# A change to a kernel

A Trainium2 kernel in Tile. Each change is traced through the code before it is run; then its result is given, and at the end why.

## The inputs

From the reference program:

~~~python
kernel_name = 'mk_gnn_ffn_d4_gnn_r16_d9afd5'
~~~

The reference program's inputs, by name, type and shape:

~~~text
x: float32 [625, 512]
src: int32 [20000]
dst: int32 [20000]
edge_type_32: int32 [20000]
edge_weight: float32 [20000]
edge_weight1: float32 [20000, 1]
L0_gnn_weight: float32 [8, 512, 512]
L0_gnn_bias: float32 [512]
L0_ffn_Wg: float32 [512, 16]
L0_ffn_bg: float32 [16]
L0_ffn_We: float32 [16, 512, 512]
L0_ffn_be: float32 [16, 512]
L1_gnn_W_conv: float32 [512, 128]
L1_gnn_b_conv: float32 [128]
L1_gnn_W_lin: float32 [128, 512]
L1_gnn_b_lin: float32 [512]
L1_ffn_gate_weight: float32 [1, 512, 8]
L1_ffn_experts: float32 [8, 512, 512]
L2_gnn_bases: float32 [8, 512, 512]
L2_gnn_w_comp: float32 [32, 8]
L2_gnn_h_bias: float32 [512]
L2_ffn_W_ih: float32 [4, 2048, 512]
L2_ffn_W_hh: float32 [4, 2048, 512]
L2_ffn_b_ih: float32 [4, 2048]
L2_ffn_b_hh: float32 [4, 2048]
L2_ffn_W_sel: float32 [4, 1536]
L2_ffn_b_sel: float32 [4]
L3_gnn_W1: float32 [512, 1024]
L3_gnn_att_src1: float32 [4, 256]
L3_gnn_att_dst1: float32 [4, 256]
L3_gnn_b1: float32 [1024]
L3_gnn_W2: float32 [1024, 1024]
L3_gnn_att_src2: float32 [4, 256]
L3_gnn_att_dst2: float32 [4, 256]
L3_gnn_b2: float32 [1024]
L3_gnn_fcW: float32 [1024, 512]
L3_gnn_fcb: float32 [512]
L3_ffn_r_w1: float32 [512, 128]
L3_ffn_r_b1: float32 [128]
L3_ffn_r_w2: float32 [128, 3]
L3_ffn_r_b2: float32 [3]
L3_ffn_wq0: float32 [512, 512]
L3_ffn_wk0: float32 [512, 512]
L3_ffn_wv0: float32 [512, 512]
L3_ffn_wo0: float32 [512, 512]
L3_ffn_wq1: float32 [512, 512]
L3_ffn_wk1: float32 [512, 256]
L3_ffn_wv1: float32 [512, 256]
L3_ffn_wo1: float32 [512, 512]
L3_ffn_wq2: float32 [512, 512]
L3_ffn_wk2: float32 [512, 64]
L3_ffn_wv2: float32 [512, 64]
L3_ffn_wo2: float32 [512, 512]
~~~

## The kernel

This version passes the check below. Parts that the changes do not touch are left out, as marked.

~~~python
from contextlib import ExitStack
import concourse.bass as bass
import concourse.tile as tile
from concourse import mybir
from concourse._compat import with_exitstack
from concourse.masks import make_identity
F32 = mybir.dt.float32
F16 = mybir.dt.float16
BF16 = mybir.dt.bfloat16
I32 = mybir.dt.int32
U32 = mybir.dt.uint32
AF = mybir.ActivationFunctionType
ALU = mybir.AluOpType
AX = mybir.AxisListType
PSUM = bass.MemoryType.PSUM
DRAM = bass.MemoryType.DRAM
N = 625
D = 512
E = 20000
P = 125
NT = N // P
DC = D // 128
EC = E // P
SPLIT = ((0, 512), (512, N))
class _Kernel:
    def __init__(self, tc, a, out):
        self.tc, self.nc, self.a, self.out = tc, tc.nc, a, out
    def row_bcast(self, ap, n, parts=P):
        return bass.AP(tensor=ap.tensor, offset=ap.offset, ap=[[0, parts], [1, n]])
    def layer_norm(self, pool):
        nc, x = self.nc, self.x
        st = pool.tile([P, NT, 6], F32, name="ln_st")
        mv = pool.tile([P, NT, 2], F32, name="ln_mv")
        rs = pool.tile([P, NT], F32, name="ln_rs")
        xn = pool.tile([P, NT, D], F32, name="ln_x")
# ... lines 36 to 46 left out
    def transpose_nodes(self, src, dst, psum):
        nc = self.nc
        for t in range(NT):
            ps = psum.tile([128, DC, P], F32, name="tr_ps")
            for c in range(DC):
                nc.tensor.transpose(ps[:, c, :], src[:, t, c * 128 : (c + 1) * 128], self.ident[:P, :P])
            nc.vector.tensor_copy(dst[:, :, t * P : (t + 1) * P], ps)
    def setup(self, ctx):
        tc, nc, a = self.tc, self.nc, self.a
        const = self.const = ctx.enter_context(tc.tile_pool(name="const", bufs=1))
        self.dram = ctx.enter_context(tc.tile_pool(name="dram", bufs=1, space=DRAM))
        self.x = const.tile([P, NT, D], F32, name="x")
        nc.sync.dma_start(self.x, a["x"].rearrange("(t p) c -> p t c", p=P))
        self.ident = const.tile([128, 128], F32, name="ident")
        make_identity(nc, self.ident)
        self.eps = const.tile([P, 1], F32, name="eps")
        nc.vector.memset(self.eps, 1e-5)
        self.ones = const.tile([128, 128], F32, name="ones")
        nc.vector.memset(self.ones, 1.0)
        self.iota = const.tile([P, N], F16, name="iota")
        nc.gpsimd.iota(self.iota, pattern=[[1, N]], base=0, channel_multiplier=0,
                       allow_small_or_imprecise_dtypes=True)
        self.node = const.tile([P, NT], F32, name="node")
        nc.gpsimd.iota(self.node, pattern=[[P, NT]], base=0, channel_multiplier=1,
                       allow_small_or_imprecise_dtypes=True)
        self.graph()
    def graph(self):
        tc, nc, a, const = self.tc, self.nc, self.a, self.const
        def edges(name, key, dtype):
            e = const.tile([P, EC], dtype, name=name)
            nc.sync.dma_start(e, a[key].rearrange("(p c) -> p c", p=P))
            return e
# ... lines 79 to 83 left out
        self.src = const.tile([P, EC], F32, name="src_f")
        self.dst = const.tile([P, EC], F32, name="dst_f")
        nc.vector.tensor_copy(self.src, self.src_i)
        nc.vector.tensor_copy(self.dst, dst_i)
        self.count = const.tile([P, NT, N], F32, name="count")
        self.deg_w = const.tile([P, NT], F32, name="deg_w")
        with tc.tile_pool(name="graph", bufs=1) as pool, tc.tile_pool(
            name="onehot", bufs=4
        ) as oh, tc.tile_pool(name="graph_ps", bufs=1, space=PSUM) as psum:
            w3 = pool.tile([P, EC, 3], BF16, name="w3")
            rest = pool.tile([P, EC], F32, name="w_rest")
# ... lines 95 to 99 left out
            R = N - 512
            main = [psum.tile([P, 512], F32, name=f"cnt{t}") for t in range(NT)]
            side = [psum.tile([P, 512], F32, name=f"cnt_side{i}") for i in range(2)]
# ... lines 103 to 106 left out
            for c in range(EC):
                s1 = oh.tile([P, N], BF16, name="src_1h")
                d1 = oh.tile([P, N], BF16, name="dst_1h")
# ... lines 110 to 123 left out
    def gather_sum(self, table, width, index, weight, finish):
        tc, nc = self.tc, self.nc
        with tc.tile_pool(name="gather", bufs=6) as gp, tc.tile_pool(
            name="wonehot", bufs=4
        ) as oh, tc.tile_pool(name="gather_ps", bufs=1, space=PSUM) as psum:
            acc = [psum.tile([P, 512], F32, name=f"acc{t}") for t in range(NT)]
            for c in range(EC):
                m = gp.tile([P, width], F32, name="msg")
# ... lines 132 to 135 left out
                w1 = oh.tile([P, N], F32, name="dst_w")
# ... lines 137 to 143 left out
    def bias_row(self, pool, key, name="bias"):
        b = pool.tile([P, D], F32, name=name)
        self.nc.sync.dma_start(b, self.row_bcast(self.a[key], D))
        return b
    def inv_sqrt(self, pool, deg, name):
        nc = self.nc
        shape = list(deg.shape)
        r = pool.tile(shape, F32, name=name)
        pos = pool.tile(shape, F32, name=name + "_pos")
        nc.vector.tensor_scalar(r, deg, 1e-30, None, op0=ALU.max)
        nc.scalar.activation(r, r, AF.Sqrt)
        nc.vector.reciprocal(r, r)
        nc.vector.tensor_scalar(pos, deg, 0.0, None, op0=ALU.is_gt)
        nc.vector.tensor_mul(r, r, pos)
        return r
    def store(self):
        self.nc.sync.dma_start(self.out.rearrange("(t p) c -> p t c", p=P), self.x)
    def l0_gnn(self):
        tc, nc, a, x = self.tc, self.nc, self.a, self.x
        K = 8
        with ExitStack() as ctx:
            pool = ctx.enter_context(tc.tile_pool(name="ch", bufs=1))
            wp = ctx.enter_context(tc.tile_pool(name="ch_w", bufs=2))
            tp = ctx.enter_context(tc.tile_pool(name="ch_t", bufs=3))
            xn = self.layer_norm(pool)
            bias = self.bias_row(pool, "L0_gnn_bias")
            lap = pool.tile([P, NT, N], F32, name="lap")
            with tc.tile_pool(name="ch_deg", bufs=1) as dp, tc.tile_pool(
                name="ch_deg_ps", bufs=1, space=PSUM
            ) as psum:
                col = psum.tile([P, NT], F32, name="deg_col")
                row = psum.tile([P, 1024], F32, name="deg_row")
# ... lines 176 to 191 left out
            psum = ctx.enter_context(tc.tile_pool(name="ch_ps", bufs=1, space=PSUM))
            acc = [psum.tile([P, D], F32, name=f"ch_acc{t}") for t in range(NT)]
            prev, cur = None, xn
            for k in range(K):
                w = wp.tile([128, DC, D], F32, name="ch_wk")
                nc.sync.dma_start(w, a["L0_gnn_weight"][k].rearrange("(c p) o -> p c o", p=128))
                if k:
                    nxt = tp.tile([P, NT, D], F32, name="ch_x")
                    for t in range(NT):
                        ps = psum.tile([P, D], F32, name="ch_l", bufs=2)
# ... lines 202 to 211 left out
                xT = wp.tile([128, DC, N], F32, name="ch_xT")
                for t in range(NT):
                    ps = psum.tile([128, DC, P], F32, name="ch_tr")
# ... lines 215 to 225 left out
    def l0_ffn(self):
        tc, nc, a, x = self.tc, self.nc, self.a, self.x
        NE = 16
        with tc.tile_pool(name="sw", bufs=1) as pool, tc.tile_pool(
            name="sw_ps", bufs=2, space=PSUM
        ) as psum, tc.tile_pool(name="sw_ps1", bufs=1, space=PSUM) as ps1:
            wg = pool.tile([128, DC, NE], F32, name="wg")
            nc.sync.dma_start(wg, a["L0_ffn_Wg"].rearrange("(c p) e -> p c e", p=128))
            bg = pool.tile([1, NE], F32, name="bg")
            nc.sync.dma_start(bg, a["L0_ffn_bg"].rearrange("(o e) -> o e", o=1))
            xn = self.layer_norm(pool)
            mean = pool.tile([128, DC], F32, name="mean")
            pm = ps1.tile([128, DC], F32, name="mean_ps")
# ... lines 239 to 243 left out
            pl = ps1.tile([1, NE], F32, name="gate_ps")
            for c in range(DC):
                nc.tensor.matmul(pl, mean[:, c : c + 1], wg[:, c, :], start=c == 0, stop=c == DC - 1)
            sc = pool.tile([1, NE], F32, name="scores")
            st = pool.tile([1, 4], F32, name="sm")
# ... lines 249 to 253 left out
            mx = pool.tile([1, 8], F32, name="mx")
            ix = pool.tile([1, 8], U32, name="ix")
            nc.vector.max_with_indices(mx, ix, sc)
            e = nc.sync.value_load(ix[0:1, 0:1], min_val=0, max_val=NE - 1)
            w = pool.tile([128, DC, D], F32, name="we")
# ... lines 259 to 261 left out
            b = pool.tile([1, D], F32, name="be")
            nc.sync.dma_start(b, a["L0_ffn_be"][bass.ds(e, 1), :])
            pg = ps1.tile([P, 1], F32, name="gate_col")
            nc.tensor.matmul(pg, self.ones[:1, :P], mx[:, 0:1], start=True, stop=True)
            gate = pool.tile([P, 1], F32, name="gate")
            nc.vector.tensor_copy(gate, pg)
            xT = pool.tile([128, DC, N], F32, name="xT")
            self.transpose_nodes(xn, xT, psum)
            for t in range(NT):
                ps = psum.tile([P, D], F32, name="y_ps")
                for c in range(DC):
                    nc.tensor.matmul(ps, xT[:, c, t * P : (t + 1) * P], w[:, c, :],
                                     start=c == 0, stop=False)
                nc.tensor.matmul(ps, self.ones[:1, :P], b, start=False, stop=True)
                nc.vector.scalar_tensor_tensor(x[:, t, :], ps, gate, x[:, t, :],
                                               op0=ALU.mult, op1=ALU.add)
    def l1_gnn(self):
        tc, nc, a, x = self.tc, self.nc, self.a, self.x
        H = 128
        with tc.tile_pool(name="gc", bufs=1) as pool:
            wc = pool.tile([128, DC, H], F32, name="wc")
            nc.sync.dma_start(wc, a["L1_gnn_W_conv"].rearrange("(c p) h -> p c h", p=128))
            wl = pool.tile([H, D], F32, name="wl")
            nc.sync.dma_start(wl, a["L1_gnn_W_lin"])
            bc = pool.tile([P, H], F32, name="bc")
            nc.sync.dma_start(bc, self.row_bcast(a["L1_gnn_b_conv"], H))
            bias = self.bias_row(pool, "L1_gnn_b_lin")
            table = self.dram.tile([N, H], F32, name="conv_table")
            xn = self.layer_norm(pool)
            deg = pool.tile([P, NT], F32, name="deg")
            nc.vector.tensor_scalar_add(deg, self.deg_w, 1.0)
            dinv = self.inv_sqrt(pool, deg, "dinv")
            h = pool.tile([P, NT, H], F32, name="h")
            agg = pool.tile([P, NT, H], F32, name="agg")
            with tc.tile_pool(name="gc_ps", bufs=2, space=PSUM) as psum:
                xT = pool.tile([128, DC, N], F32, name="xT")
                self.transpose_nodes(xn, xT, psum)
                for t in range(NT):
                    ps = psum.tile([P, H], F32, name="h_ps")
# ... lines 301 to 305 left out
            def finish(t, ps):
                nc.vector.tensor_add(agg[:, t, :], ps, h[:, t, :])
                nc.vector.scalar_tensor_tensor(agg[:, t, :], agg[:, t, :], dinv[:, t : t + 1], bc,
                                               op0=ALU.mult, op1=ALU.add)
            self.gather_sum(table, H, self.src_i, self.ew, finish)
            with tc.tile_pool(name="gc_ps2", bufs=2, space=PSUM) as psum, tc.tile_pool(
                name="gc2", bufs=2
            ) as p2:
                for t in range(NT):
                    pt = psum.tile([H, P], F32, name="aggT_ps")
                    nc.tensor.transpose(pt, agg[:, t, :], self.ident[:P, :P])
                    aT = p2.tile([H, P], F32, name="aggT")
                    nc.scalar.copy(aT, pt)
                    ps = psum.tile([P, D], F32, name="lin_ps")
                    nc.tensor.matmul(ps, aT, wl, start=True, stop=True)
                    nc.vector.tensor_add(x[:, t, :], x[:, t, :], bias)
                    nc.vector.tensor_add(x[:, t, :], ps, x[:, t, :])
    def l1_ffn(self):
        tc, nc, a, x = self.tc, self.nc, self.a, self.x
        NE, ITERS = 8, 8
        M = N // NE
        with ExitStack() as ctx:
            pool = ctx.enter_context(tc.tile_pool(name="ec", bufs=1))
            p2 = ctx.enter_context(tc.tile_pool(name="ec2", bufs=2))
            psum = ctx.enter_context(tc.tile_pool(name="ec_ps", bufs=2, space=PSUM))
            gw = pool.tile([128, DC, NE], F32, name="gw")
            nc.sync.dma_start(gw, a["L1_ffn_gate_weight"].rearrange("h (c p) e -> p (h c) e", p=128))
            xn = self.layer_norm(pool)
            xT = pool.tile([128, DC, N], F32, name="xT")
            self.transpose_nodes(xn, xT, psum)
            g = pool.tile([P, NT, NE], F32, name="gates")
            for t in range(NT):
                ps = psum.tile([P, NE], F32, name="small_ps")
# ... lines 339 to 342 left out
            for _ in range(ITERS):
                ps = psum.tile([P, NE], F32, name="small_ps")
                for t in range(NT):
                    nc.tensor.matmul(ps, self.ones[:P, :P], g[:, t, :], start=t == 0, stop=t == NT - 1)
                rc = p2.tile([P, NE], F32, name="rc")
                nc.vector.reciprocal(rc, ps)
                nc.vector.tensor_mul(g, g, rc[:, None, :].to_broadcast([P, NT, NE]))
                rr = p2.tile([P, NT], F32, name="rr")
# ... lines 351 to 353 left out
            before = pool.tile([P, NT, N], BF16, name="before")
            for t in range(NT):
                nc.vector.tensor_scalar(before[:, t, :], self.iota, self.node[:, t : t + 1], None,
                                        op0=ALU.is_lt)
            gt = pool.tile([P, NT, NE], F32, name="greater")
            eq = pool.tile([P, NT, NE], F32, name="equal")
            scratch = pool.tile([P, N], BF16, name="scratch")
            for e in range(NE):
                pr = psum.tile([P, 1024], F32, name="row_ps", bufs=1)
# ... lines 363 to 366 left out
                row = p2.tile([P, N], F32, name="row")
# ... lines 368 to 376 left out
            sel = pool.tile([P, NT, NE], F32, name="sel")
            nc.vector.tensor_scalar(sel, gt, float(M), None, op0=ALU.is_lt)
            free = pool.tile([P, NT, NE], F32, name="free")
            nc.vector.tensor_scalar(free, sel, -1.0, 1.0, op0=ALU.mult, op1=ALU.add)
            for e in range(NE - 2, -1, -1):
                nc.vector.tensor_mul(sel[:, :, e], sel[:, :, e], free[:, :, e + 1])
                nc.vector.tensor_mul(free[:, :, e], free[:, :, e], free[:, :, e + 1])
            nc.vector.tensor_mul(sel, sel, g)
            for e in range(NE):
                w = p2.tile([128, DC, D], F32, name="expert")
                nc.sync.dma_start(w, a["L1_ffn_experts"][e].rearrange("(c p) o -> p c o", p=128))
                for t in range(NT):
                    ps = psum.tile([P, D], F32, name="y_ps")
# ... lines 390 to 394 left out
    def l2_gnn(self):
        tc, nc, a, x = self.tc, self.nc, self.a, self.x
        R, NB = 32, 8
        table = self.dram.tile([R * N, D], F32, name="rel_table")
        with tc.tile_pool(name="rg", bufs=1) as pool, tc.tile_pool(name="rg2", bufs=2) as p2:
            bases = pool.tile([128, NB, DC, D], F32, name="bases")
            for b in range(NB):
                nc.sync.dma_start(bases[:, b], a["L2_gnn_bases"][b].rearrange("(c p) o -> p c o", p=128))
            wc = pool.tile([128, R, NB], F32, name="w_comp")
# ... lines 404 to 407 left out
            with tc.tile_pool(name="rg_ps", bufs=2, space=PSUM) as psum:
                xn = self.layer_norm(pool)
                xT = pool.tile([128, DC, N], F32, name="xT")
                self.transpose_nodes(xn, xT, psum)
                for r in range(R):
                    w = p2.tile([128, DC, D], F32, name="w_rel")
# ... lines 414 to 420 left out
                    h = p2.tile([P, NT, D], F32, name="h_rel")
                    for t in range(NT):
                        ps = psum.tile([P, D], F32, name="h_ps")
# ... lines 424 to 430 left out
        with tc.tile_pool(name="rs", bufs=1) as pool:
            bias = self.bias_row(pool, "L2_gnn_h_bias")
            row = pool.tile([P, EC], F32, name="row_f")
            idx = pool.tile([P, EC], I32, name="row_i")
# ... lines 435 to 437 left out
            def finish(t, ps):
                nc.vector.tensor_add(x[:, t, :], x[:, t, :], bias)
                nc.vector.tensor_add(x[:, t, :], ps, x[:, t, :])
            self.gather_sum(table, D, idx, self.ew1, finish)
    def l2_ffn(self):
        tc, nc, a, x = self.tc, self.nc, self.a, self.x
        S, G, ROW = 4, 8192, 2052
        with ExitStack() as ctx:
            wpool = ctx.enter_context(tc.tile_pool(name="whh", bufs=1))
            whh = wpool.tile([128, S, DC, DC, D], F32, name="whh")
            for s in range(S):
                for j in range(DC):
                    rows = a["L2_ffn_W_hh"][s, j].rearrange("(b n) (j g) -> n b j g", n=32, g=D)
                    for b in range(DC):
                        nc.sync.dma_start(whh[32 * j : 32 * j + 32, s, b, :, 0:256], rows[:, b, :, 256:512])
                        nc.sync.dma_start(whh[32 * j : 32 * j + 32, s, b, :, 256:512], rows[:, b, :, 0:256])
            wsel = wpool.tile([128, DC, S], F32, name="wsel")
            nc.sync.dma_start(
                wsel, a["L2_ffn_W_sel"][2 * D : 3 * D, :].rearrange("(k p) s -> p k s", p=128)
            )
            wrep = wpool.tile([128, 2, 128], F32, name="wrep")
            nc.vector.memset(wrep, 1.0)
            wt = a["L2_ffn_W_sel"].tensor
            for j in range(DC):
                for v in range(2):
                    lo = 32 * j + S * (1 - v)
                    nc.scalar.dma_start(
                        wrep[lo : lo + S, v, :],
                        bass.AP(tensor=wt, offset=a["L2_ffn_W_sel"].offset + (v * D + j * 128) * S,
                                ap=[[1, S], [S, 128]]),
                    )
            gxp = self.dram.tile([N, DC, 3, ROW], BF16, name="gxp")
            hs = self.dram.tile([N, D], F32, name="hs")
            guesses = self.dram.tile([1, N], U32, name="guesses")
            with ExitStack() as gin:
                pool = gin.enter_context(tc.tile_pool(name="gin", bufs=1))
                psum = gin.enter_context(tc.tile_pool(name="gin_ps", bufs=2, space=PSUM))
                xT = pool.tile([128, DC, N], F32, name="xT")
                with tc.tile_pool(name="gin_ln", bufs=1) as lp:
                    self.transpose_nodes(self.layer_norm(lp), xT, psum)
                p2 = gin.enter_context(tc.tile_pool(name="gin2", bufs=2))
                bsel = pool.tile([P, S], F32, name="bsel")
                nc.sync.dma_start(bsel, self.row_bcast(a["L2_ffn_b_sel"], S))
                def summands(out, value, shape):
                    rest = p2.tile([P] + shape, F32, name="rest_%d" % len(shape))
                    nc.scalar.copy(out[:, 0], value)
                    nc.gpsimd.tensor_sub(rest, value, out[:, 0])
                    nc.scalar.copy(out[:, 1], rest)
                    nc.vector.tensor_sub(out[:, 2], rest, out[:, 1])
                xls = pool.tile([P, NT, S], F32, name="xls")
                xl3 = pool.tile([P, 3, NT, S], BF16, name="xl3")
                for t in range(NT):
                    ps = psum.tile([P, S], F32, name="xl_ps")
# ... lines 491 to 495 left out
                top = pool.tile([P, NT], F32, name="top")
                less = pool.tile([P, NT, S], F32, name="less")
                pred = pool.tile([P, NT], F32, name="pred")
                pred_i = pool.tile([P, NT], U32, name="pred_i")
                nc.vector.tensor_reduce(top, xls, axis=AX.X, op=ALU.max)
                nc.vector.tensor_tensor(less, xls, top[:, :, None].to_broadcast([P, NT, S]), op=ALU.is_lt)
                for s in (1, 0):
                    nc.vector.scalar_tensor_tensor(pred, less[:, :, 2] if s else pred, 1.0, less[:, :, s],
                                                   op0=ALU.add, op1=ALU.mult)
                nc.vector.tensor_copy(pred_i, pred)
                nc.scalar.dma_start(guesses.rearrange("o (t p) -> p (o t)", p=P), pred_i)
                for t in range(NT):
                    for j in range(DC):
                        nc.scalar.dma_start(gxp[t * P : (t + 1) * P, j, :, 4 * D :], xl3[:, :, t, :])
                wih = a["L2_ffn_W_ih"].rearrange("(k p) g -> p k g", p=128)
                for c in range(G // D):
                    cs = slice(c * D, (c + 1) * D)
                    off, j, s0 = (256, 0)[c // 8], c // 2 % 4, c % 2 * 2
                    w = p2.tile([128, DC, D], F32, name="wih")
                    nc.sync.dma_start(w, wih[:, :, cs])
                    b1 = p2.tile([P, D], F32, name="bih")
                    b2 = p2.tile([P, D], F32, name="bhh")
# ... lines 518 to 520 left out
                    for t in range(NT):
                        ps = psum.tile([P, D], F32, name="gx_ps")
                        o = p2.tile([P, D], F32, name="gxo")
                        o3 = p2.tile([P, 3, D], BF16, name="gxo3")
# ... lines 525 to 529 left out
                        for s in range(2):
                            at = (s0 + s) * D + off
                            nc.sync.dma_start(gxp[t * P : (t + 1) * P, j, :, at : at + 256],
                                              o3[:, :, s * 256 : (s + 1) * 256])
            self.recurrence(ctx, whh, wrep, gxp, hs, guesses)
            pool = ctx.enter_context(tc.tile_pool(name="hsb", bufs=2))
            for t in range(NT):
                hsb = pool.tile([P, D], F32, name="hsb")
                nc.sync.dma_start(hsb, hs[t * P : (t + 1) * P, :])
                nc.vector.tensor_add(x[:, t, :], x[:, t, :], hsb)
    def recurrence(self, ctx, whh, wrep, gxp, hs, guesses):
        tc, nc = self.tc, self.nc
        S, ROW, HB, CP = 4, 2052, 5, 8
        PE, DVE, ACT, SP = nc.tensor, nc.vector, nc.scalar, nc.sync
        st = ctx.enter_context(tc.tile_pool(name="cell", bufs=1))
        psum = ctx.enter_context(tc.tile_pool(name="cell_ps", bufs=1, space=PSUM))
        f = lambda name, *shape: st.tile([128, *shape], F32, name=name)
        c, cf, iw, ig, so, tg, tcn, hw, hT = (
            f(n, 128) for n in ("c", "cf", "iw", "ig", "so", "tg", "tcn", "hw", "hT")
        )
        sif, pa, hb = f("sif", 256), f("pa", 2), f("hb", 2 * HB, 128)
        mx = st.tile([1, 8], F32, name="mx")
        ix = st.tile([1, 8], U32, name="ix")
        guess = st.tile([1, N], U32, name="guess")
        nc.scalar.dma_start(guess, guesses)
        gs = st.tile([128, ROW], BF16, name="gs")
        pick = st.tile([128, 128], BF16, name="pick")
        hot = st.tile([128, D], BF16, name="hot")
        quarter = f("quarter", DC)
        three = st.tile([128, 1], BF16, name="three")
        sets = f("sets", 2, S)
        IF = psum.tile([128, D], F32, name="gate_if")
        G = psum.tile([128, D], F32, name="gate_g")
        O = psum.tile([128, D], F32, name="gate_o")
        lg = psum.tile([1, D], F32, name="logits")
        idle = psum.tile([128, D], F32, name="idle")
# ... lines 566 to 570 left out
        )
        nc.vector.tensor_copy(three, quarter[:, 0:1])
        for v in range(2):
            nc.vector.tensor_reduce(
                sets[:, v], self.ident.rearrange("p (j r) -> p r j", r=32)[:, S * v : S * v + S, :],
                axis=AX.X, op=ALU.add,
            )
        nc.vector.memset(gs, 0.0)
        nc.vector.memset(hot, 1.0)
        nc.vector.memset(c, 0.0)
        nc.vector.memset(lg[:, :8], -3.0e38)
        sem = lambda n: tc.alloc_semaphore("cell_" + n)
        s_gx, s_free, s_if, s_g, s_o, s_lg, s_act, s_c, s_v, s_h, s_hw, s_ix, s_t, s_o0, s_o1 = (
            sem(n) for n in "gx free if g o lg act c v h hw ix t out0 out1".split()
        )
        s_out = (s_o0, s_o1)
        banks = ((IF, 256, D, s_if), (G, 128, 256, s_g), (O, 0, 128, s_o))
        def after(ins, s, value):
            return ins.wait_op(s, value, "sem-ge")
        def inputs(s, last):
            for out, lo, hi, done in banks:
                m = PE.matmul(out[:, : hi - lo], pick, gs[:, s * D + lo : s * D + hi],
                              start=True, stop=last, skip_group_check=True)
                yield m, done
        def state(s, bank):
            out, lo, hi, done = bank
            for b in range(DC):
                for j in range(DC):
                    yield PE.matmul(out[32 * j : 32 * j + 32, : hi - lo],
                                    hT[:, 32 * b + CP : 32 * b + CP + 1].to_broadcast([128, 32]),
                                    whh[:, s, b, j, lo:hi], start=False, stop=b == DC - 1,
                                    skip_group_check=True)
        def busy(n, cols):
            for _ in range(n):
                PE.matmul(idle[:, :cols], hot[:, :128], hot[:, :cols], start=True, stop=True)
        with tc.tile_critical():
            after(PE.nop(), s_gx, 16)
            for m, done in inputs(0, True):
                m.then_inc(done)
            PE.drain().then_inc(s_free)
            step, rows, picks, acts, tries, cur = (
                PE.alloc_register("cell_" + n) for n in ("step", "rows", "picks", "acts", "tries", "cur")
            )
            PE.reg_mov(step, 1)
            PE.reg_mov(rows, 32)
            PE.reg_mov(picks, 2)
            PE.reg_mov(acts, 3)
            PE.reg_mov(tries, 0)
            uid = f"cell{nc.next_id()}_"
            part = lambda name: nc.body(uid + name, valid_engines=[mybir.EngineType.PE])
            def tree(kind):
                PE.br_lt(cur, 2, on_true=f"{uid}{kind}_01", on_false=f"{uid}{kind}_23")
                for lo in (0, 2):
                    with part(f"{kind}_{lo}{lo + 1}"):
                        PE.br_lt(cur, lo + 1, on_true=f"{uid}{kind}{lo}", on_false=f"{uid}{kind}{lo + 1}")
            with PE.Fori(0, N - 1):
                PE.reg_load(cur, guess[0:1, bass.ds(nc.snap(step, engines=[mybir.EngineType.PE], min_val=1, max_val=N - 1), 1)])
                tree("guess")
                for s in range(S):
                    with part(f"guess{s}"):
                        after(PE.matmul(lg[:, :S], three, gs[:, S * D :], start=True, stop=False), s_gx, rows)
                        after(PE.matmul(lg[:, :S], pa[:, 0:1], sets[:, 0], start=False, stop=False), s_c, step)
                        for i, (m, _) in enumerate(inputs(s, False)):
                            if i == 0:
                                after(m, s_act, acts)
                        busy(1, 384)
                        for i, m in enumerate(state(s, banks[0])):
                            if i == 0:
                                after(m, s_t, step)
                            if i == DC - 1:
                                after(PE.matmul(lg[:, :S], pa[:, 1:2], sets[:, 1], start=False, stop=True),
                                      s_hw, step).then_inc(s_lg)
                        after(PE.reg_add(tries, tries, 1), s_ix, picks)
                        PE.reg_load(cur, ix[0:1, 0:1])
                        PE.br_eq(cur, s, on_true=f"{uid}right{s}", on_false=f"{uid}wrong")
                    with part(f"again{s}"):
                        for _ in inputs(s, False):
                            pass
                        for i, m in enumerate(state(s, banks[0])):
                            if i == 0:
                                m.then_inc(s_free)
                        PE.br(f"{uid}rest{s}")
                    with part(f"right{s}"):
                        PE.nop().then_inc(s_free)
                        PE.br(f"{uid}rest{s}")
                    with part(f"rest{s}"):
                        for i, m in enumerate(state(s, banks[1])):
                            if i == 0:
                                m.then_inc(s_if)
                        m.then_inc(s_g)
                        for m in state(s, banks[2]):
                            pass
                        m.then_inc(s_o)
                        PE.br(f"{uid}end")
                with part("wrong"):
                    tree("again")
                nc.switch_bb(f"{uid}end")
                for r, by in ((step, 1), (rows, 16), (picks, 2), (acts, 4)):
                    PE.reg_add(r, r, by)
            for t in range(N):
                after(ACT.activation(sif, IF[:, :256], AF.Sigmoid), s_if, t + 1).then_inc(s_act)
                after(ACT.activation(tg, G[:, :128], AF.Tanh), s_g, t + 1).then_inc(s_act)
                after(ACT.activation(so, O[:, :128], AF.Sigmoid), s_o, t + 1).then_inc(s_act)
                after(ACT.activation(tcn, c, AF.Tanh), s_c, t + 1).then_inc(s_act)
            for t in range(N):
                h = hb[:, t % (2 * HB), :]
                after(DVE.tensor_mul(iw, sif[:, 0:128], wrep[:, 1]), s_act, 4 * t + 1).then_inc(s_v)
                DVE.tensor_mul(cf, sif[:, 128:256], c).then_inc(s_v)
                DVE.wait_ge(s_v, 3 * t + 1)
                after(DVE.tensor_mul(ig, iw, tg), s_act, 4 * t + 2).then_inc(s_v)
                after(
                    DVE.scalar_tensor_tensor(c, cf, 1.0, ig, op0=ALU.mult, op1=ALU.add,
                                             accum_out=pa[:, 0:1]), s_v, 3 * t + 3,
                ).then_inc(s_c)
                if t >= 2 * HB:
                    DVE.wait_ge(s_out[t // HB % 2], 16 * (t // HB // 2))
                after(DVE.tensor_mul(h, so, tcn), s_act, 4 * t + 4).then_inc(s_h)
                if t < N - 1:
                    after(DVE.transpose(hT, h), s_h, t + 1).then_inc(s_t)
                    DVE.scalar_tensor_tensor(hw, h, 1.0, wrep[:, 0], op0=ALU.mult, op1=ALU.mult,
                                             accum_out=pa[:, 1:2]).then_inc(s_hw)
                    after(DVE.max(mx, lg[:, :8]), s_lg, t + 1).then_inc(s_ix)
                    after(DVE.max_index(ix, mx, lg[:, :8]), s_ix, 2 * t + 1).then_inc(s_ix)
            def rows_out(t):
                g = t // HB
                after(
                    SP.dma_start(
                        hs[g * HB : (g + 1) * HB, :].rearrange("t (j n) -> j t n", j=DC),
                        hb.rearrange("(j r) t n -> j r t n", r=32)[:, CP, g % 2 * HB : (g % 2 + 1) * HB, :],
                    ), s_h, t + 1,
                ).then_inc(s_out[g % 2], 16)
            for t in range(N):
                d = SP.dma_start(gs[: 3 * DC, :], gxp[t].rearrange("j q g -> (j q) g"))
                if t:
                    after(d, s_free, t)
                d.then_inc(s_gx, 16)
                if t >= HB and t % HB == 1:
                    rows_out(t - 2)
# ... lines 709 to 711 left out
    def l3_gnn(self):
        tc, nc, a, x = self.tc, self.nc, self.a, self.x
        HEADS, HID = 4, 256
        HC = HEADS * HID
        with ExitStack() as ctx:
            pool = ctx.enter_context(tc.tile_pool(name="ga", bufs=1))
            p2 = ctx.enter_context(tc.tile_pool(name="ga2", bufs=2))
            xn = self.layer_norm(pool)
            cnt = pool.tile([P, NT, N], F32, name="cnt_loops")
            neg = pool.tile([P, NT, N], F32, name="neg")
            for t in range(NT):
                nc.vector.scalar_tensor_tensor(cnt[:, t, :], self.iota, self.node[:, t : t + 1],
                                               self.count[:, t, :], op0=ALU.is_equal, op1=ALU.add)
                nc.vector.tensor_scalar(neg[:, t, :], cnt[:, t, :], 0.0, -1e30, op0=ALU.is_equal,
                                        op1=ALU.mult)
            fT = pool.tile([128, HC // 128, N], F32, name="fT")
            with tc.tile_pool(name="ga_tr", bufs=2, space=PSUM) as psum:
                self.transpose_nodes(xn, fT[:, :DC, :], psum)
            def layer(n, kc):
                h = pool.tile([P, NT, HC], F32, name="h")
                att = pool.tile([P, 2, HC], F32, name="att")
                nc.sync.dma_start(att[:, 0, :], self.row_bcast(a[f"L3_gnn_att_src{n}"], HC))
                nc.sync.dma_start(att[:, 1, :], self.row_bcast(a[f"L3_gnn_att_dst{n}"], HC))
                b = pool.tile([128, HC // 128], F32, name="b")
                nc.sync.dma_start(b, a[f"L3_gnn_b{n}"].rearrange("(c p) -> p c", p=128))
                al = pool.tile([P, 2, HEADS, NT], F32, name="al")
                scr = pool.tile([P, HID], F32, name="scr")
                wsrc = a[f"L3_gnn_W{n}"].rearrange("(c p) o -> p c o", p=128)
                with tc.tile_pool(name="ga_h", bufs=2, space=PSUM) as psum:
                    for lo in range(0, HC, 512):
                        w = p2.tile([128, 8, 512], F32, name="w")
                        nc.sync.dma_start(w[:, :kc], wsrc[:, :, lo : lo + 512])
                        for t in range(NT):
                            ps = psum.tile([P, 512], F32, name="h_ps")
                            for c in range(kc):
                                nc.tensor.matmul(ps, fT[:, c, t * P : (t + 1) * P], w[:, c, :],
                                                 start=c == 0, stop=c == kc - 1)
                            nc.scalar.copy(h[:, t, lo : lo + 512], ps)
                for t in range(NT):
                    for hd in range(HEADS):
# ... lines 752 to 757 left out
                with tc.tile_pool(name="ga_ps", bufs=2, space=PSUM) as psum:
                    for hd in range(HEADS):
                        attention(h, al, b, hd, psum)
            def attention(h, al, b, hd, psum):
                pr = psum.tile([P, 1024], F32, name="blk_ps")
# ... lines 763 to 767 left out
                row = p2.tile([P, N], F32, name="row")
                nc.scalar.copy(row[:, : 4 * P], pr[:, : 4 * P])
                nc.scalar.copy(row[:, 4 * P :], pr[:, 512 : 512 + P])
                m = p2.tile([P, NT], F32, name="m")
                sm = p2.tile([P, NT], F32, name="sm")
                ad = al[:, 1, hd, :]
                pT = p2.tile([P, NT, N], F32, name="pT", bufs=1)
                z = p2.tile([P, NT, N], F32, name="z", bufs=1)
# ... lines 776 to 792 left out
                for c in range(HID // 128):
                    cc = hd * (HID // 128) + c
                    ps = psum.tile([128, 1024], F32, name="o_ps")
                    for lo, hi in SPLIT:
                        for k in range(NT):
                            nc.tensor.matmul(ps[:, lo:hi], h[:, k, cc * 128 : (cc + 1) * 128],
                                             pT[:, k, lo:hi], start=k == 0, stop=k == NT - 1)
                    nc.scalar.activation(fT[:, cc, :], ps[:, :N], AF.Relu, bias=b[:, cc : cc + 1])
            layer(1, DC)
            layer(2, HC // 128)
            bias = self.bias_row(pool, "L3_gnn_fcb")
            with tc.tile_pool(name="ga_fc", bufs=2, space=PSUM) as psum:
                w = p2.tile([128, 8, 512], F32, name="w")
                nc.sync.dma_start(w, a["L3_gnn_fcW"].rearrange("(c p) o -> p c o", p=128))
                for t in range(NT):
                    ps = psum.tile([P, D], F32, name="fc_ps")
# ... lines 809 to 813 left out
    def transpose_square(self, src, dst, t, psum):
        nc = self.nc
        ps = psum.tile([P, 1024], F32, name="blk_ps")
        for k in range(NT):
            o = k * P if k < 4 else 512
            nc.tensor.transpose(ps[:, o : o + P], src[:, k * P : (k + 1) * P], self.ident[:P, :P])
        ts = slice(t * P, (t + 1) * P)
        nc.scalar.copy(dst[:, :4, ts], ps[:, : 4 * P].rearrange("p (k q) -> p k q", q=P))
        nc.vector.tensor_copy(dst[:, 4, ts], ps[:, 512 : 512 + P])
    def l3_ffn(self):
        tc, nc, a, x = self.tc, self.nc, self.a, self.x
        HEADS, DK, NO, RH = 8, 64, 3, 128
        with ExitStack() as ctx:
            pool = ctx.enter_context(tc.tile_pool(name="at", bufs=1))
            p2 = ctx.enter_context(tc.tile_pool(name="at2", bufs=2))
            r1 = pool.tile([128, DC, RH], F32, name="r1")
            nc.sync.dma_start(r1, a["L3_ffn_r_w1"].rearrange("(c p) h -> p c h", p=128))
            rb1 = pool.tile([RH, 1], F32, name="rb1")
            nc.sync.dma_start(rb1, a["L3_ffn_r_b1"].rearrange("(p o) -> p o", o=1))
            r2 = pool.tile([RH, NO], F32, name="r2")
            nc.sync.dma_start(r2, a["L3_ffn_r_w2"])
            rb2 = pool.tile([1, NO], F32, name="rb2")
            nc.sync.dma_start(rb2, a["L3_ffn_r_b2"].rearrange("(o e) -> o e", o=1))
            xn = self.layer_norm(pool)
            xT = pool.tile([128, DC, N], F32, name="xT")
            mean = pool.tile([128, DC], F32, name="mean")
            hid = pool.tile([RH, 1], F32, name="hid")
            sc = pool.tile([1, 8], F32, name="scores")
            st = pool.tile([1, 4], F32, name="sm")
            mx = pool.tile([1, 8], F32, name="mx")
            ix = pool.tile([1, 8], U32, name="ix")
            with tc.tile_pool(name="at_ps0", bufs=1, space=PSUM) as ps1:
                self.transpose_nodes(xn, xT, ps1)
                pm = ps1.tile([128, DC], F32, name="mean_ps")
# ... lines 848 to 852 left out
                ph = ps1.tile([RH, 1], F32, name="hid_ps")
# ... lines 854 to 856 left out
                pl = ps1.tile([1, NO], F32, name="lg_ps")
                nc.tensor.matmul(pl, hid, r2, start=True, stop=True)
                nc.vector.memset(sc, -1.0)
                nc.vector.tensor_add(sc[:, :NO], pl, rb2)
            s3 = sc[:, :NO]
            nc.vector.tensor_reduce(st[:, 0:1], s3, axis=AX.X, op=ALU.max, negate=True)
            nc.scalar.activation(s3, s3, AF.Exp, bias=st[:, 0:1], accum_out=st[:, 1:2])
            nc.vector.reciprocal(st[:, 2:3], st[:, 1:2])
            nc.vector.tensor_scalar(s3, s3, st[:, 2:3], None, op0=ALU.mult)
            nc.vector.max_with_indices(mx, ix, sc)
            e = nc.sync.value_load(ix[0:1, 0:1], min_val=0, max_val=NO - 1)
            ws = []
            for name in ("wq", "wk", "wv", "wo"):
                w = pool.tile([128, DC, D], F32, name=name)
                nc.sync.dma_start(
                    w, a[f"L3_ffn_{name}"][bass.ds(e, 1)].rearrange("e (c p) o -> p (e c) o", p=128)
                )
                ws.append(w)
            wq, wk, wv, wo = ws
            qT = pool.tile([128, DC, N], F32, name="qT")
            kT = pool.tile([128, DC, N], F32, name="kT")
            v = pool.tile([P, NT, D], F32, name="v")
            oT = pool.tile([128, DC, N], F32, name="oT")
            psum = ctx.enter_context(tc.tile_pool(name="at_ps", bufs=2, space=PSUM))
            for dst, w in ((qT, wq), (kT, wk)):
                for m in range(DC):
                    ps = psum.tile([128, 1024], F32, name="big_ps")
                    for lo, hi in SPLIT:
                        for c in range(DC):
                            nc.tensor.matmul(ps[:, lo:hi], w[:, c, m * 128 : (m + 1) * 128],
                                             xT[:, c, lo:hi], start=c == 0, stop=c == DC - 1)
                    nc.scalar.copy(dst[:, m, :], ps[:, :N])
            for t in range(NT):
                ps = psum.tile([P, 1024], F32, name="big_ps")
# ... lines 891 to 895 left out
            for hd in range(HEADS):
                rows, m = slice((hd % 2) * DK, (hd % 2 + 1) * DK), hd // 2
                pT = p2.tile([P, NT, N], F32, name="pT")
                for t in range(NT):
                    ps = psum.tile([P, 1024], F32, name="big_ps")
                    for lo, hi in SPLIT:
                        nc.tensor.matmul(ps[:, lo:hi], qT[rows, m, t * P : (t + 1) * P],
                                         kT[rows, m, lo:hi], start=True, stop=True)
                    sm = p2.tile([P, 4], F32, name="smx")
                    nc.vector.tensor_reduce(sm[:, 0:1], ps[:, :N], axis=AX.X, op=ALU.max)
                    nc.vector.tensor_scalar_mul(sm[:, 1:2], sm[:, 0:1], -scale)
                    p = p2.tile([P, N], F32, name="p")
# ... lines 908 to 912 left out
                ps = psum.tile([128, 1024], F32, name="big_ps")
                for lo, hi in SPLIT:
                    for k in range(NT):
                        nc.tensor.matmul(ps[rows, lo:hi], v[:, k, hd * DK : (hd + 1) * DK],
                                         pT[:, k, lo:hi], start=k == 0, stop=k == NT - 1)
                nc.vector.tensor_copy(oT[rows, m, :], ps[rows, :N])
            for t in range(NT):
                ps = psum.tile([P, 1024], F32, name="big_ps")
# ... lines 921 to 924 left out
_STAGES = ("l0_gnn", "l0_ffn", "l1_gnn", "l1_ffn", "l2_gnn", "l2_ffn", "l3_gnn", "l3_ffn")
@with_exitstack
def kernel_body(ctx: ExitStack, tc, a, out):
    k = _Kernel(tc, a, out)
    k.setup(ctx)
    for stage in _STAGES:
        getattr(k, stage)()
    k.store()
def _layouts(a):
# ... lines 934 to 944 left out
    for w in ("wq", "wk", "wv", "wo"):
        sets = []
        for i in range(3):
            m = a.pop(f"L3_ffn_{w}{i}")
            heads = m.shape[1] // 64
            sets.append(np.repeat(m.reshape(512, heads, 64), 8 // heads, axis=1).reshape(512, 512))
        a[f"L3_ffn_{w}"] = np.stack(sets)
    for k in ("edge_weight1", "L2_gnn_w_comp", "L3_gnn_att_src1", "L3_gnn_att_dst1",
              "L3_gnn_att_src2", "L3_gnn_att_dst2"):
        a[k] = a[k].reshape(-1)
    return {k: np.ascontiguousarray(v) for k, v in a.items()}
def kernel(**inputs):
# ... lines 957 to 960 left out
    for name, v in _layouts(inputs).items():
        arrays[f"in_{name}"] = v
        aps[name] = nc.dram_tensor(
            f"in_{name}", v.shape, mybir.dt.from_np(v.dtype), kind="ExternalInput"
        ).ap()
    out = nc.dram_tensor("out", (N, D), F32, kind="ExternalOutput").ap()
# ... lines 967 to 971 left out
~~~

## The check

Each version is built for the chip and then run in the instruction-level simulator with its race detector on. The run must end, and the outputs must be finite and agree with the reference within bounds. A version can fail by a data race, a semaphore race, a deadlock, NaN or inf, wrong values, a read of memory that it has not written, or a refusal by the build. The simulator fills memory that was never written with NaN and refuses most reads of bytes that still belong to an earlier tile. Tile gives a tile its slot at its first write; tiles of one tag take their slots in the order in which the code first writes them, while other ready work may be reordered; a deadlock over slots is found when the kernel is built.

## Change 1, to the kernel above

~~~diff
--- before.py
+++ after.py
@@ -550,8 +550,9 @@
         sif, pa, hb = f("sif", 256), f("pa", 2), f("hb", 2 * HB, 128)
         mx = st.tile([1, 8], F32, name="mx")
         ix = st.tile([1, 8], U32, name="ix")
-        guess = st.tile([1, N], U32, name="guess")
-        nc.scalar.dma_start(guess, guesses)
+        guess = st.tile([1, N + 1], U32, name="guess")
+        nc.vector.memset(guess, S)
+        nc.scalar.dma_start(guess[:, :N], guesses)
         gs = st.tile([128, ROW], BF16, name="gs")
         pick = st.tile([128, 128], BF16, name="pick")
         hot = st.tile([128, D], BF16, name="hot")
@@ -580,8 +581,8 @@
         nc.vector.memset(c, 0.0)
         nc.vector.memset(lg[:, :8], -3.0e38)
         sem = lambda n: tc.alloc_semaphore("cell_" + n)
-        s_gx, s_free, s_if, s_g, s_o, s_lg, s_act, s_c, s_v, s_h, s_hw, s_ix, s_t, s_o0, s_o1 = (
-            sem(n) for n in "gx free if g o lg act c v h hw ix t out0 out1".split()
+        s_gx, s_free, s_in, s_if, s_g, s_o, s_lg, s_act, s_c, s_v, s_h, s_hw, s_ix, s_t, s_o0, s_o1 = (
+            sem(n) for n in "gx free in if g o lg act c v h hw ix t out0 out1".split()
         )
         s_out = (s_o0, s_o1)
         banks = ((IF, 256, D, s_if), (G, 128, 256, s_g), (O, 0, 128, s_o))
@@ -608,65 +609,78 @@
             for m, done in inputs(0, True):
                 m.then_inc(done)
             PE.drain().then_inc(s_free)
-            step, rows, picks, acts, tries, cur = (
-                PE.alloc_register("cell_" + n) for n in ("step", "rows", "picks", "acts", "tries", "cur")
+            step, rows, picks, acts, nodes, tries, redone, cur, nxt = (
+                PE.alloc_register("cell_" + n)
+                for n in "step rows picks acts nodes tries redone cur nxt".split()
             )
-            PE.reg_mov(step, 1)
-            PE.reg_mov(rows, 32)
-            PE.reg_mov(picks, 2)
-            PE.reg_mov(acts, 3)
-            PE.reg_mov(tries, 0)
+            for r, v in ((step, 1), (rows, 32), (picks, 2), (acts, 3), (nodes, 2), (tries, 0), (redone, 0)):
+                PE.reg_mov(r, v)
+            PE.reg_load(cur, guess[0:1, 1:2])
             uid = f"cell{nc.next_id()}_"
-            part = lambda name: nc.body(uid + name, valid_engines=[mybir.EngineType.PE])
-            def tree(kind):
-                PE.br_lt(cur, 2, on_true=f"{uid}{kind}_01", on_false=f"{uid}{kind}_23")
-                for lo in (0, 2):
-                    with part(f"{kind}_{lo}{lo + 1}"):
-                        PE.br_lt(cur, lo + 1, on_true=f"{uid}{kind}{lo}", on_false=f"{uid}{kind}{lo + 1}")
-            with PE.Fori(0, N - 1):
-                PE.reg_load(cur, guess[0:1, bass.ds(nc.snap(step, engines=[mybir.EngineType.PE], min_val=1, max_val=N - 1), 1)])
-                tree("guess")
-                for s in range(S):
-                    with part(f"guess{s}"):
-                        after(PE.matmul(lg[:, :S], three, gs[:, S * D :], start=True, stop=False), s_gx, rows)
-                        after(PE.matmul(lg[:, :S], pa[:, 0:1], sets[:, 0], start=False, stop=False), s_c, step)
-                        for i, (m, _) in enumerate(inputs(s, False)):
-                            if i == 0:
-                                after(m, s_act, acts)
-                        busy(1, 384)
-                        for i, m in enumerate(state(s, banks[0])):
-                            if i == 0:
-                                after(m, s_t, step)
-                            if i == DC - 1:
-                                after(PE.matmul(lg[:, :S], pa[:, 1:2], sets[:, 1], start=False, stop=True),
-                                      s_hw, step).then_inc(s_lg)
-                        after(PE.reg_add(tries, tries, 1), s_ix, picks)
-                        PE.reg_load(cur, ix[0:1, 0:1])
-                        PE.br_eq(cur, s, on_true=f"{uid}right{s}", on_false=f"{uid}wrong")
-                    with part(f"again{s}"):
-                        for _ in inputs(s, False):
-                            pass
-                        for i, m in enumerate(state(s, banks[0])):
-                            if i == 0:
-                                m.then_inc(s_free)
-                        PE.br(f"{uid}rest{s}")
-                    with part(f"right{s}"):
-                        PE.nop().then_inc(s_free)
-                        PE.br(f"{uid}rest{s}")
-                    with part(f"rest{s}"):
-                        for i, m in enumerate(state(s, banks[1])):
-                            if i == 0:
-                                m.then_inc(s_if)
-                        m.then_inc(s_g)
-                        for m in state(s, banks[2]):
-                            pass
-                        m.then_inc(s_o)
-                        PE.br(f"{uid}end")
-                with part("wrong"):
-                    tree("again")
-                nc.switch_bb(f"{uid}end")
-                for r, by in ((step, 1), (rows, 16), (picks, 2), (acts, 4)):
-                    PE.reg_add(r, r, by)
+            only = [mybir.EngineType.PE]
+            part = lambda name: nc.body(uid + name, valid_engines=only)
+            goto = lambda name: PE.br(uid + name)
+            less = lambda v, yes, no: PE.br_lt(cur, v, on_true=uid + yes, on_false=uid + no)
+            node = nc.snap(nodes, engines=only, min_val=2, max_val=N)
+            goto("guess")
+            with part("guess"):
+                less(2, "guess01", "guess23")
+            with part("guess01"):
+                less(1, "guess0", "guess1")
+            with part("guess23"):
+                less(3, "guess2", "guess3+")
+            with part("guess3+"):
+                less(4, "guess3", "end")
+            for s in range(S):
+                with part(f"guess{s}"):
+                    after(PE.matmul(lg[:, :S], three, gs[:, S * D :], start=True, stop=False), s_gx, rows)
+                    after(PE.matmul(lg[:, :S], pa[:, 0:1], sets[:, 0], start=False, stop=False), s_c, step)
+                    for i, (m, _) in enumerate(inputs(s, False)):
+                        if i == 0:
+                            after(m, s_act, acts)
+                    busy(1, 384)
+                    PE.reg_load(nxt, guess[0:1, bass.ds(node, 1)])
+                    for i, m in enumerate(state(s, banks[0])):
+                        if i == 0:
+                            after(m, s_t, step)
+                        if i == DC - 1:
+                            after(PE.matmul(lg[:, :S], pa[:, 1:2], sets[:, 1], start=False, stop=True),
+                                  s_hw, step).then_inc(s_lg)
+                    after(PE.reg_add(tries, tries, 1), s_ix, picks)
+                    PE.reg_load(cur, ix[0:1, 0:1])
+                    goto(f"check{s}")
+                with part(f"check{s}"):
+                    PE.br_eq(cur, s, on_true=f"{uid}rest{s}", on_false=f"{uid}wrong")
+                with part(f"rest{s}"):
+                    for i, m in enumerate(state(s, banks[1])):
+                        if i == 0:
+                            m.then_inc(s_if)
+                        if i == DC - 1:
+                            PE.nop().then_inc(s_free)
+                    m.then_inc(s_g)
+                    for m in state(s, banks[2]):
+                        pass
+                    m.then_inc(s_o)
+                    for r, by in ((step, 1), (rows, 16), (picks, 2), (acts, 4), (nodes, 1)):
+                        PE.reg_add(r, r, by)
+                    PE.reg_mov(cur, nxt)
+                    goto("guess")
+                with part(f"again{s}"):
+                    for _ in inputs(s, False):
+                        pass
+                    for i, m in enumerate(state(s, banks[0])):
+                        if i == 0:
+                            m.then_inc(s_in)
+                    PE.reg_add(redone, redone, 1)
+                    PE.wait_ge(s_in, redone)
+                    goto(f"check{s}")
+            with part("wrong"):
+                less(2, "again01", "again23")
+            with part("again01"):
+                less(1, "again0", "again1")
+            with part("again23"):
+                less(3, "again2", "again3")
+            nc.switch_bb(f"{uid}end")
             for t in range(N):
                 after(ACT.activation(sif, IF[:, :256], AF.Sigmoid), s_if, t + 1).then_inc(s_act)
                 after(ACT.activation(tg, G[:, :128], AF.Tanh), s_g, t + 1).then_inc(s_act)
~~~

### Trace

1. Hunks in order.
- Hunk 1: `guess` grows to `[1, N + 1]`, VectorE memsets it to `S` = 4, and the DMA fills `guess[:, :N]`.
- Hunk 2: new semaphore `s_in`.
- Hunk 3: the `PE.Fori` loop becomes a branch graph with new registers `nodes`, `redone`, `nxt` and a snap `node`. `guess[1]` is loaded before the loop and `nxt` inside `guess{s}`. `right{s}` is removed, and its `PE.nop().then_inc(s_free)` moves into `rest{s}`. `again{s}` now increments `s_in`, waits on it, and goes to `check{s}`.

2. `guess` writers. The memset and the DMA are traced outside `tile_critical`, so Tile orders the write-after-write. Bytes 0..624 come from the DMA, and element 625 holds 4 from the memset. Growth is 4 bytes. `reg_load(cur, guess[0:1, 1:2])` reads a written element.

3. Index and exit. `nodes` starts at 2, and the trip with `step` = k should load `guess[k+1]`. Trip 1 loads `guess[2]`, trip 300 loads `guess[301]`, trip 624 loads `guess[625]` = 4, inside 626 elements and within `max_val=N`. With `cur` = 4 the path is `less(2)` false, `less(3)` false, `less(4)` false, then `end`. That makes 624 trips, equal to `Fori(0, N - 1)`.

4. The snap. `node = nc.snap(nodes, ...)` is now taken once, before `goto("guess")`, while `nodes` is rewritten every trip. If the value follows the register, step 3 holds. If it is a copy frozen at 2, `nxt` is always `guess[2]` < 4, the exit is never taken, and trip 625 waits on `s_gx` ≥ 10016. Only 625 × 16 = 10000 ever arrives, so the run would hang at the very end. The Trainium skill does not say which case holds, so this stays open as a late, possible fault.

5. Counts on the right-guess path. `rows` = 16(k+1), `picks` = 2k and `acts` = 4k−1 are unchanged. Each trip passes `rest{s}` exactly once, giving one increment each of `s_if`, `s_g`, `s_o` and `s_free`. The drain gives `s_free` = 1, and trip k gives k+1. SP's `after(d, s_free, t)` for t = 1 is met by the drain, and t = k+1 by trip k. The last wait, t = 624, is met in trip 623. All counts match.

6. Removed block `right{s}`. It held no wait, only the nop increment. In the old path the nop followed `after(PE.reg_add(tries, tries, 1), s_ix, picks)` and the branch. That wait blocks the sequencer until VectorE's `max_index`, which follows `DVE.max` waiting on `s_lg`. `s_lg` fires on completion of the logits matmul, issued after the `gs` readers (`lg` with `gs[:, S * D :]` and the three `inputs`). The Trainium skill, "PSUM — Partial Sum Buffer", states that matmuls start and complete in program order. It also warns that an increment on a trailing nop can fire while earlier matmuls are only dispatched. The question is therefore whether the moved nop still has a completion wait behind it on both paths.

7. Right path, trip 1, `cur` = s. The `s_ix` ≥ 2 wait passes, then `check{s}`, then `rest{s}`: four `state(s, banks[1])` matmuls, which read `hT` and `whh` and not `gs`, then the nop. Every `gs` read of this trip completed before `s_lg`, hence before the `s_ix` wait, hence before the nop. The DMA into `gs[:12]` for t = 2 is ordered after them.

8. Wrong path, guess s', true set s. `wrong` selects `again{s}`, and three `inputs` matmuls read `gs` again. The first `state` matmul carries `then_inc(s_in)`, which fires on completion, after the three `inputs` by matmul order. `redone` becomes 1 on the first miss, and `PE.wait_ge(s_in, redone)` waits for 1. On the m-th miss both equal m. There is one producer and one increment per miss, and the previous increment was waited for before the next is issued, so only one increment can meet each wait. The nop in `rest{s}` comes after this wait in sequencer order. If the standalone wait is folded into a neighbour, that neighbour is the `goto(f"check{s}")` branch, still ahead of the nop. `check{s}` sees `cur` = s and goes to `rest{s}` with no loop, since `cur` is untouched in `again{s}`. The reuse of `gs` is covered on this path too.

9. Is `s_free` unambiguous? The increments are now the drain plus one nop per trip. Increment k+1 needs `s_gx` ≥ 16(k+1), which is the DMA for t = k, which followed SP's wait for `s_free` ≥ k. Each increment is ordered after the previous wait. On `s_gx` only one DMA is in flight at a time, for the same reason.

10. Deadlock from the later nop? The first four G-bank matmuls carry no waits. SP's row t = k+1 is first needed in trip k+1. `rows_out` waits on `s_h`, which depends on `s_o` of an earlier trip. No cycle forms.

11. Neighbours of the added instructions. `reg_load(nxt, ...)` sits between `busy` and the `state` matmuls and reads `guess`, which nothing writes inside the section. The nop sits between G matmuls i = 3 and i = 4. After the loop `m` is still the last generator matmul, so `m.then_inc(s_g)` lands on i = 15. The register adds now follow `m.then_inc(s_o)` inside `rest{s}`, the same position in the stream as the old `end` block, after every wait using those registers in this trip. `reg_mov(cur, nxt)` follows the last use of `cur` in `check{s}`.

12. PSUM. `s_if` fires on the first G matmul, after all IF matmuls complete, on both paths. In `again{s}`, `inputs` restarts IF, G and O with `start=True`, before `s_if`, `s_g` and `s_o` of this trip. ScalarE's reads of the previous step finished at `s_act` ≥ `acts`. `ix` is rewritten only after the next `s_lg`, issued after `reg_load(cur, ix...)`.

13. Build items. There are nine registers in place of six plus the loop counter, one more semaphore, and a block name containing `+`. The Trainium skill does not say whether these are refused. Lines 566–570 and 709–711 of `recurrence` are left out and are not guessed at.

14. Forecast. No fault certain on every schedule appears. The possible ones, in order met, are a build refusal of the hand-built graph, a race report on `gs` through the nop increment, and the hang of step 4. The riskiest new access is SP's write of `gs` released by the moved nop after a wrong guess. `PE.wait_ge(s_in, redone)` closes it, and the `s_ix` wait closes the right path. The version is expected to pass.

Verdict before the run: it passes the check (chance of passing: 62 in 100).

### Result

The version deadlocked.

~~~text
DeadlockException: Deadlock detected!
simulate(): machine quiescent with 31 timeline(s) still parked — deadlock:
  core 0 I-11831: parked on SemWait { wait: SyncWait { sync_type: semaphore, id: 100, ant_name: Some("cell_gx"), wait_mode: sem_ge_reg, wait_value: None, wait_reg: Some("PE_cell_rows") }, receive_overhead_ns: 29 }
[cut]
~~~

## Trying a fix

Step 4's frozen copy is the fault: PE's parked wait on `cell_gx` against `PE_cell_rows` fits its 10016 over 10000, though the cut message prints neither number. The repair can snap `nodes` anew each trip, inside `guess{s}`; block `guess` also runs at exit, where the index would be 626.

~~~diff
--- before.py
+++ after.py
@@ -622,5 +622,4 @@
             goto = lambda name: PE.br(uid + name)
             less = lambda v, yes, no: PE.br_lt(cur, v, on_true=uid + yes, on_false=uid + no)
-            node = nc.snap(nodes, engines=only, min_val=2, max_val=N)
             goto("guess")
             with part("guess"):
@@ -640,5 +639,5 @@
                             after(m, s_act, acts)
                     busy(1, 384)
-                    PE.reg_load(nxt, guess[0:1, bass.ds(node, 1)])
+                    PE.reg_load(nxt, guess[0:1, bass.ds(nc.snap(nodes, engines=only, min_val=2, max_val=N), 1)])
                     for i, m in enumerate(state(s, banks[0])):
                         if i == 0:
~~~

Each `guess{s}` now takes its own value of `nodes`, so trip 624 loads `guess[625]` = 4 and the graph leaves through `end` after 624 trips. Four snaps in place of one may need more registers, a count that the build could refuse, and a race on the wrong-guess path may still show. Both risks look smaller than the fault removed. Chance of passing: 83 in 100.

The patched version passed the check.

The pass confirms that a snap taken in each `guess{s}` lets the loop reach its exit in the simulator; the patched version was not run on a chip. The patch cures the fault and adds no ordering. It keeps the early load of `nxt`, the branch graph and the moved nop, and gives up only the single shared `node` for four snaps, one per block. The run does not test `again{s}` apart from the rest.

## Why change 1 failed

A snap takes the register's value where it stands and does not follow a later `reg_add`. The rule comes from the failing run together with the repair that passed. The earlier kernel was protected twice: its snap of `step` stood inside the loop, at the load, and `PE.Fori(0, N - 1)` ended the loop whatever was loaded. With the frozen index the wait cannot be met, so a chip would hang too (not run).

The trace in hindsight. Step 4 described this hang with the right numbers, then stopped: "so this stays open as a late, possible fault". The exit in step 3 and its 624 trips hold only if `node` follows `nodes`. Step 14 did not settle that: it found "No fault certain on every schedule", listed the hang only as a possible fault and forecast a pass. The printed code pointed the other way: the passing kernel calls `nc.snap(step, ...)` inside the loop body, directly at the load, and the change hoists the snap while making the loaded value the only route to the exit. With a frozen value the hang comes on every schedule, so it outranked the other doubts. Step 11 looked at `reg_load(nxt, ...)` but checked only who writes `guess`, not its index.

Step 2's "Bytes 0..624" should read elements. The moved nop, the nine registers and the `guess3+` name also stand in the patched version, so the build does not refuse them; its simulator pass settles nothing about the chip.

To carry over. When a change moves `nc.snap` of a register out of a loop that rewrites the register, trace the loop with the value fixed at the snap. If the exit depends on that value, compare the next trip's wait with the total that the producer can ever deliver.
